# A change to a kernel

A Trainium2 kernel in raw Bass. Each change is traced through the code before it is run; then its result is given, and at the end why.

## The inputs

From the reference program:

~~~python
kernel_name = 'mk_seq_postln_d1_jaxref_r4_e3fa3f'
~~~

The reference program's inputs, by name, type and shape:

~~~text
L0_attn_x: float32 [4, 1024, 256]
L0_attn_w_wave: float32 [256, 24]
L0_attn_b_wave: float32 [24]
L0_attn_w_query: float32 [256, 128]
L0_attn_b_query: float32 [128]
L0_attn_key_weight: float32 [16]
L0_attn_w_se1: float32 [256, 64]
L0_attn_b_se1: float32 [64]
L0_attn_w_se2: float32 [64, 256]
L0_attn_b_se2: float32 [256]
L0_attn_w_out: float32 [256, 256]
L0_ffn_ln1_w: float32 [256]
L0_ffn_ln1_b: float32 [256]
L0_ffn_w_qkv: float32 [256, 768]
L0_ffn_w_proj: float32 [256, 256]
L0_ffn_ln2_w: float32 [256]
L0_ffn_ln2_b: float32 [256]
L0_ffn_gate_w: float32 [256, 8]
L0_ffn_gate_b: float32 [8]
L0_ffn_w1: float32 [8, 256, 1024]
L0_ffn_w2: float32 [8, 1024, 256]
~~~

## The kernel

This version passes the check below. Parts that the changes do not touch are left out, as marked.

~~~python
import concourse.bass as bass
from concourse import mybir
from contextlib import ExitStack
F32 = mybir.dt.float32
BF16 = mybir.dt.bfloat16
I32 = mybir.dt.int32
U16 = mybir.dt.uint16
ALU = mybir.AluOpType
ACT = mybir.ActivationFunctionType
AX = mybir.AxisListType
P = 128
B, L, C = 4, 1024, 256
TOKENS = B * L
TILES = TOKENS // P
BT = L // P
KC = C // P
# ... lines 17 to 19 left out
NW = 3 * WH + WH * POS
SE = C // 4
H, DK = 16, 16
E, HID = 8, 1024
MT = TILES + E - 1
REGION = TOKENS + P
ROW = 2 * C + 4
EPS = 1e-5
class Chain:
    def __init__(self, eng, sem, base=0):
        self.eng, self.sem, self.base, self.n = eng, sem, base, 0
# ... lines 31 to 34 left out
    def wait(self, n=None):
# ... lines 36 to 39 left out
def build(nc, io, dr):
    with ExitStack() as top:
        sems = {}
        def sem(name):
            assert name not in sems
            sems[name] = top.enter_context(nc.semaphore(name))
            return sems[name]
        def sb(ctx, name, shape, dt=F32):
            return ctx.enter_context(nc.sbuf_tensor(name, shape, dt))
        def ps(ctx, name, shape, dt=F32):
            return ctx.enter_context(nc.psum_tensor(name, shape, dt))
        ident = sb(top, "ident", [P, P])
# ... lines 52 to 69 left out
        w2 = sb(top, "w2", [P, HID // P, E, C])
        w_in = sem("experts_in")
        with ExitStack() as ctx:
            attention(nc, sem, lambda *a: sb(ctx, *a), lambda *a: ps(ctx, *a), io, dr, ident, w1, w2, w_in, proj_loads, projs_in)
        expert, at = sb(top, "expert", [1, MT], I32), sb(top, "tile_row", [1, MT], I32)
# ... lines 75 to 100 left out
def project_waves(nc, sem, sb, ps, io, ident, kw, tanhs, qk):
# ... lines 102 to 104 left out
    bias = sb("pw_bias", [P, NW])
# ... lines 106 to 108 left out
    pT = ps("pw_pT", [P, KC, L])
    pW = ps("pw_pW", [P, BT // 2, 2, C])
    w_in, x_in = sem("wave_w_in"), [sem(f"wave_x_in{i}") for i in range(2)]
    turned, evac, mm = sem("wave_x_turned"), sem("wave_xT_ready"), sem("wave_projected")
# ... lines 113 to 116 left out
    def row(a, n):
        return a.rearrange("(o n) -> o n", o=1).to_broadcast([P, n])
    with nc.Block() as block:
# ... lines 120 to 126 left out
        def _(a):
# ... lines 128 to 130 left out
            a.dma_start(bias[:, 3 * WH:NW], row(io["L0_attn_b_query"], WH * POS)).then_inc(w_in, 16)
            a.dma_start(kw[:], row(io["L0_attn_key_weight"], POS)).then_inc(w_in, 16)
            def evacuate(b):
                a.wait_ge(turned, b + 1)
                if b >= 2:
                    a.wait_ge(mm, b - 1)
                nc.scalar.copy(xT[b % 2][:, 1, :], pT[:, 1, :]).then_inc(evac, 1)
            evacuate(0)
            for b in range(B):
# ... lines 140 to 147 left out
                at = tanhs[:, b * BT:(b + 1) * BT, :, :]
                nc.scalar.activation(at[:, :, 0:3:2, :], act4[:, :, 0:3:2, :], ACT.Tanh, scale=0.5).then_inc(tanhed, 1)
                nc.scalar.activation(at[:, :, 1, :], act4[:, :, 1, :], ACT.Tanh).then_inc(tanhed, 1)
            a.wait_ge(tanhed, 2 * B)
        @block.tensor
        def _(pe):
            def turn(b):
                pe.wait_ge(x_in[b % 2], 16 * (b // 2 + 1))
                if b:
                    pe.wait_ge(evac, 2 * b)
                for k in range(KC):
                    for t in range(BT):
                        last = nc.tensor.transpose(pT[:, k, t * P:(t + 1) * P], xb[b % 2][:, t, k * P:(k + 1) * P], ident[:])
                last.then_inc(turned, 1)
            turn(0)
            pe.wait_ge(w_in, 5 * 16)
# ... lines 164 to 176 left out
        def _(dve):
            def evacuate(b):
                dve.wait_ge(turned, b + 1)
                if b >= 2:
                    dve.wait_ge(mm, b - 1)
                nc.vector.tensor_copy(xT[b % 2][:, 0, :], pT[:, 0, :]).then_inc(evac, 1)
            evacuate(0)
            dve.wait_ge(w_in, 5 * 16)
            for b in range(B):
# ... lines 186 to 190 left out
                nc.vector.tensor_tensor(pre[:].rearrange("p (s t) n -> p s t n", t=2), pW3,
                                        bias[:].unsqueeze(1).unsqueeze(1).to_broadcast([P, BT // 2, 2, NW]),
                                        ALU.add).then_inc(biased, 1)
                dve.wait_ge(silued, b + 1)
                nc.vector.tensor_tensor(prod[:].rearrange("p t (h d) -> p (t h) d", h=WH),
                                        act[:, :, 3 * WH:NW].rearrange("p t (h d) -> p t h d", h=WH),
                                        kw[:].unsqueeze(1).to_broadcast([P, BT * WH, POS]).rearrange("p (t h) d -> p t h d", h=WH),
                                        ALU.mult).then_inc(qprod, 1)
# ... lines 199 to 202 left out
def wave_normalisers(nc, sem, sb, par, tanhs, qk, dr):
# ... lines 204 to 220 left out
    consts, d, acted, asked = sem("wn_consts"), sem("wn_dve"), sem("wn_acted"), sem("wn_asked")
# ... lines 222 to 229 left out
    with nc.Block() as block:
        @block.gpsimd
        def _(pool):
            nc.gpsimd.iota(lpos[:], pattern=[[0, B], [P, BT]], base=0, channel_multiplier=1,
                           allow_small_or_imprecise_dtypes=True).then_inc(consts, 1)
            nc.gpsimd.iota(steps[:], pattern=[[1, STEPS]], base=-REACH, channel_multiplier=0,
                           allow_small_or_imprecise_dtypes=True).then_inc(consts, 1)
            nc.gpsimd.iota(ks[:], pattern=[[1, NK]], base=0, channel_multiplier=0,
                           allow_small_or_imprecise_dtypes=True).then_inc(consts, 1)
            nc.gpsimd.iota(far[:], pattern=[[-1, NK]], base=1000, channel_multiplier=0,
                           allow_small_or_imprecise_dtypes=True).then_inc(consts, 1)
        @block.vector
        def _(dve):
# ... lines 243 to 251 left out
            dve.wait_ge(consts, 4)
# ... lines 253 to 284 left out
            v.scalar_tensor_tensor(out=lnD[:], in0=Z[:], scalar=1e-8, in1=Es[:], op0=ALU.mult, op1=ALU.add).then_inc(asked, 1)
# ... lines 286 to 288 left out
        def _(a):
            a.wait_ge(asked, 1)
            nc.scalar.activation(big[:], big2[:], ACT.Exp).then_inc(acted, 1)
            nc.scalar.activation(env[:], tk[:], ACT.Exp, scale=-1.0).then_inc(acted, 1)
            a.wait_ge(asked, 2)
            nc.scalar.activation(m2[:], lnD[:], ACT.Ln).then_inc(acted, 1)
def wave_sampling(nc, sem, sb, ps, io, dr, ident, identb, par, later, later_in):
    MAGIC = 1.5 * 2.0 ** 23
    NEAR, EDGE = 2, 16
# ... lines 298 to 316 left out
    RING = 3
# ... lines 318 to 326 left out
    with ExitStack() as ctx:
# ... lines 328 to 355 left out
        with nc.Block() as block, nc.allow_non_contiguous_dma(reason="per-channel vectors"):
            @block.sync
            def _(sp):
# ... lines 359 to 365 left out
                def store(n, hq):
                    sp.wait_ge(acc_out, OUT0 + n * 2 + hq + 1)
                    sp.dma_start(outT[hq, :, bass.ds(n * (G * P), G * P)], ot[hq][:]).then_inc(ot_out[hq], 16)
# ... lines 369 to 387 left out
            def _(pool):
# ... lines 389 to 396 left out
                def unit(n, g):
                    pool.wait_ge(full, FULL0 + (n - 1) * UCH + NCH)
                    for r in range(G):
                        pool.wait_ge(kstep, KSTEP0 + (n * G + r + 1) * KSTEPS)
                        nc.gpsimd.tensor_tensor(HE[:, r, :, :, :], edges(HB[g][:], [0, QUAD], g, r), none, ALU.add).then_inc(hit_edge, 1)
                    for q in range(2):
                        pool.wait_ge(full, FULL0 + (n - 1) * UCH + NCH * (1 + QUAD * (q + 1)))
                        for r in range(G):
                            pool.wait_ge(ready, READY0 + (n * WH + QUAD * q + QUAD - 1) * G + r + 1)
                            nc.gpsimd.tensor_tensor(AE[q][:, r, :, :, :], edges(A[:], [WTOT, QUAD], g, r), none, ALU.add).then_inc(edge, 1)
# ... lines 407 to 412 left out
            def _(a):
                a.sem_inc(ready, READY0)
                a.sem_inc(acc_out, OUT0)
                def locate(n, g, r):
                    t = bass.ds(n * G + r, 1)
                    a.wait_ge(rounded, n * G + r + 1)
                    nc.scalar.activation(raw[r % 2][:, 0:width[g][r]], mrows(g, r), ACT.Identity,
                                         bias=par["mid"][:, t], scale=par["invf"][:, t]).then_inc(raw_ready, 1)
                def place(n, g, r):
                    w, t = width[g][r], bass.ds(n * G + r, 1)
                    a.wait_ge(rounded, ROUNDED0 + n * G + r + 1)
                    nc.scalar.activation(pos[r % 2][:, 0:w], step[r % 2][:, 0:w], ACT.Identity,
                                         bias=par["lpos"][:, t], scale=par["freq"][:, t]).then_inc(placed, 1)
                def exps(n, g, h):
# ... lines 427 to 429 left out
                    for r in range(G):
# ... lines 431 to 433 left out
                        nc.scalar.activation(A[:, h % QUAD, cols(g, r)], KB[g][:, cols(g, r)], ACT.Exp,
                                             bias=par["beta"][:, t, h], scale=par["alpha"][:, t, h]).then_inc(ready, 1)
# ... lines 436 to 467 left out
            def _(dve):
# ... lines 469 to 473 left out
                def steps(n, g, r, link):
                    w, k = width[g][r], n * G + r
                    t, u = bass.ds(n * G + r, 1), r % 2
                    if link == 0:
                        dve.wait_ge(raw_ready, k + 1)
                        v.tensor_scalar(step[u][:, 0:w], raw[u][:, 0:w], MAGIC, MAGIC, ALU.add, ALU.subtract).then_inc(whole, 1)
# ... lines 480 to 486 left out
                    elif link == LATER:
                        dve.wait_ge(placed, k + 1)
                        v.scalar_tensor_tensor(out=pos[u][:, 0:w], in0=pos[u][:, 0:w], scalar=par["phase"][:, t],
                                               in1=mrows(g, r), op0=ALU.add, op1=ALU.subtract).then_inc(kstep, 1)
# ... lines 491 to 501 left out
                def drain(n, g, c, h):
# ... lines 503 to 509 left out
                    else:
                        v.tensor_tensor(AT[h // QUAD][:, home(h, m[0]):home(h, m[-1]) + 1, :].rearrange("p s l -> p (s l)"),
                                        p[:, 0:len(m) * P], mask, ALU.mult).then_inc(free, 1)
# ... lines 513 to 535 left out
            def _(pe):
                pe.sem_inc(full, FULL0)
                pe.sem_inc(mm, MM0)
                def turn(n, g, h, c):
                    if c == 0 and h is None:
                        pe.wait_ge(kstep, KSTEP0 + (n + 1) * G * KSTEPS)
                    elif c == 0:
                        pe.wait_ge(ready, READY0 + (n * WH + h + 1) * G)
                    q = (c if h is None else NCH * (1 + h) + c)
                    pe.wait_ge(free, n * UCH + q + 1)
                    p, m = pA[q % RING], chunk(h, c)
                    if m[-1] >= NS:
                        if h is None:
                            pe.wait_ge(hit_edge, n * G + G)
                        else:
                            pe.wait_ge(edge, 2 * G * n + G * (h // QUAD + 1))
                    for s in m:
                        to = slice((s - m[0]) * P, (s - m[0] + 1) * P)
                        if s < NS:
                            j, r = slots[g][s]
                            at = off[g][r] + EDGE + (j - near(g, r)[0]) * P
                            hit, a = HB[g][:, at:at + P], A[:, (h or 0) % QUAD, at:at + P]
                        else:
                            hit = HE[:, s - NS, :, :, :].rearrange("p h e n -> p (h e n)")
                            a = AE[(h or 0) // QUAD][:, s - NS, :, :, :].rearrange("p h e n -> p (h e n)")
                        if h is None:
                            last = nc.tensor.transpose(p[:].bitcast(BF16)[:, to], hit, identb[:])
                        else:
                            last = nc.tensor.transpose(p[:, to], a, ident[:])
                    last.then_inc(full, 1)
                def products(n, g, hq, i):
# ... lines 567 to 577 left out
                    rs = [r for jj, r in slots[g] if jj == j]
# ... lines 579 to 606 left out
def gate_weights(sb, io):
    wse1, wse2, wout = sb("gp_wse1", [P, KC, SE]), sb("gp_wse2", [SE, KC, P]), sb("gp_wout", [P, KC, C])
    wqkv, bse1, bse2 = sb("gp_wqkv", [P, KC, 3 * C]), sb("gp_bse1", [SE, 1]), sb("gp_bse2", [P, KC])
    ln_w, ln_b = sb("gp_lnw", [P, KC]), sb("gp_lnb", [P, KC])
# ... lines 611 to 619 left out
def gate_and_project(nc, sem, sb, ps, io, dr, ident, weights, w_in):
    T = 4
    N = T * P
    CHUNKS = TOKENS // N
    PARTS = 6
    wse1, wse2, wout, wqkv, bse1, bse2, ln_w, ln_b = weights
# ... lines 626 to 628 left out
    so, res, y0, n1 = sb("gp_so", [P, T, C]), sb("gp_res", [P, T, C]), sb("gp_y0", [P, T, C]), sb("gp_n1", [P, T, C])
    st, mv = sb("gp_st", [P, T, 6]), sb("gp_mv", [P, T, 2])
    eps, power = sb("gp_eps", [P, T]), sb("gp_power", [P, T])
    seen = sb("gp_seen", [P, 1])
    ve, rs, vn, rs2 = (sb("gp_" + n, [P, T]) for n in ("ve", "rs", "vn", "rs2"))
    zT = sb("gp_zT", [P, KC, N])
# ... lines 635 to 639 left out
    o_in, x_in, ones, half = (sem("gp_" + n) for n in ("o_in", "x_in", "consts", "half_bias"))
    se1, silu1, se2, tanhed, gate, outed, silu3 = (sem("gp_" + n) for n in ("se1", "silu1", "se2", "tanh", "gated", "wout", "silu3"))
    added, stats, aggred, inv, y0d, n1d, turned, zd = (sem("gp_" + n) for n in ("added", "stats", "aggr", "rstd", "y0", "n1", "turned", "z"))
    part, hi, left, midd, lo, vd = (sem("gp_" + n) for n in ("part", "hi", "rest", "mid", "lo", "v"))
    y_out, v_out, waited = sem("gp_y_out"), sem("gp_v_out"), sem("gp_waited")
# ... lines 645 to 657 left out
    with nc.Block() as block, nc.allow_non_contiguous_dma(reason="per-channel vectors"):
        @block.sync
        def _(sp):
            def load_sums(i):
                if not isinstance(i, int) or i >= 2:
                    sp.wait_ge(se1, i)
                sp.dma_start(oT[:, bass.ds(i % 2, 1), :, :].rearrange("p o k n -> p (o k) n"), oT_d[:, :, bass.ds(i * N, N)]).then_inc(o_in, 16)
            def load_x(i):
                sp.wait_ge(added, i)
# ... lines 667 to 672 left out
            def store_v(c):
                sp.wait_ge(vd, c * 2 + 2)
                sp.dma_start(tokens(dr["v"], c), vb[:].rearrange("p t h d -> p t (h d)")).then_inc(v_out, 16)
            def chunk(i, prev):
# ... lines 677 to 684 left out
                sp.dma_start(tokens(dr["y0"], i), y0[:]).then_inc(y_out, 16)
# ... lines 686 to 706 left out
        def _(a):
            a.wait_ge(half, 1)
            def gate_in(i):
# ... lines 710 to 712 left out
                nc.scalar.activation(s1[:], p1[:], ACT.Silu, bias=bse1[:, 0:1]).then_inc(silu1, 1)
            def gate_out(i):
                if not isinstance(i, int) or i:
                    a.wait_ge(gate, i)
                for k in range(KC):
                    a.wait_ge(se2, i * KC + k + 1)
                    nc.scalar.activation(th[:, k, :], pA[:, k, :], ACT.Tanh, bias=hb2[:, k:k + 1], scale=0.5).then_inc(tanhed, 1)
            def output(i):
                a.wait_ge(outed, i + 1)
                a.wait_ge(added, i)
                nc.scalar.activation(so[:], pO[:], ACT.Silu, scale=0.5).then_inc(silu3, 1)
            def z(i):
                a.wait_ge(turned, i + 1)
                for k in range(KC):
                    nc.scalar.activation(zT[:, k, :], pA[:, k, :], ACT.Identity, bias=ln_b[:, k:k + 1],
                                         scale=ln_w[:, k:k + 1]).then_inc(zd, 1)
            def top(c, q):
# ... lines 730 to 732 left out
                a.activation(split[u][:, 0, :], pQ[q % 3][:], ACT.Copy, scale=DK ** -0.5 if q < 2 else 1.0).then_inc(hi, 1)
# ... lines 734 to 764 left out
        def _(dve):
            v = nc.vector
            dve.wait_ge(w_in, WAITS)
            v.tensor_scalar(hb2[:], bse2[:], 0.5, None, ALU.mult).then_inc(half, 1)
            def remain(c, q):
# ... lines 770 to 772 left out
                v.scalar_tensor_tensor(out=rest[u][:], in0=pQ[q % 3][:], scalar=DK ** -0.5 if q < 2 else 1.0,
                                       in1=split[u][:, 0, :], op0=ALU.mult, op1=ALU.subtract).then_inc(left, 1)
            def gate_sums(i):
# ... lines 776 to 778 left out
                v.scalar_tensor_tensor(out=gated[:], in0=th[:], scalar=1.0,
                                       in1=oT[:, bass.ds(i % 2, 1), :, :].rearrange("p o k n -> p (o k) n"), op0=ALU.add,
                                       op1=ALU.mult).then_inc(gate, 1)
            def chunk(i, prev, more):
                dve.wait_ge(silu3, i + 1)
                dve.wait_ge(x_in, i * 16 + 16)
                v.tensor_tensor(res[:], so[:], xc[:], ALU.add).then_inc(added, 1)
                dve.wait_ge(added, i + 1)
                for t in range(T):
                    v.bn_stats(st[:, t, :], res[:, t, :]).then_inc(stats, 1)
                dve.wait_ge(stats, i * T + T)
                v.tensor_copy(seen[:], st[:, T - 1, 0:1]).then_inc(waited, 1)
                for t in range(T):
                    v.bn_aggr(mv[:, t, :], st[:, t, :]).then_inc(aggred, 1)
# ... lines 793 to 795 left out
                dve.wait_ge(inv, i * INV + 2)
                if not isinstance(i, int) or i:
                    dve.wait_ge(y_out, i * 16)
                for t in range(T):
                    v.tensor_scalar(y0[:, t, :], res[:, t, :], mv[:, t, 0:1], rs[:, t:t + 1],
                                    ALU.subtract, ALU.mult).then_inc(y0d, 1)
                dve.wait_ge(inv, i * INV + INV)
                for t in range(T):
                    dve.wait_ge(y0d, i * T + t + 1)
                    v.tensor_scalar(n1[:, t, :], y0[:, t, :], rs2[:, t:t + 1], None, ALU.mult).then_inc(n1d, 1)
# ... lines 806 to 816 left out
        def _(pool):
# ... lines 818 to 822 left out
            def low(c, q):
                u = q % 2
                pool.wait_ge(midd, c * 4 + q + 1)
                g.tensor_tensor(split[u][:, 2, :], rest[u][:], split[u][:, 1, :], ALU.subtract).then_inc(lo, 1)
            def chunk(i, prev):
                c = Chain(pool, inv, i * INV)
                pool.wait_ge(aggred, i * T + T)
# ... lines 830 to 846 left out
        def _(pe):
            pe.wait_ge(w_in, WAITS)
            def parts(c, q):
                pe.wait_ge(zd, c * KC + KC)
# ... lines 851 to 873 left out
            def excite(i):
                pe.wait_ge(silu1, i + 1)
                if not isinstance(i, int) or i >= 2:
                    pe.wait_ge(zd, (i - 1) * KC)
                for k in range(KC):
                    nc.tensor.matmul(pA[:, k, :], wse2[:, k, :], s1[:], start=True, stop=True).then_inc(se2, 1)
            def chunk(i, prev, more):
# ... lines 881 to 900 left out
                pe.wait_ge(tanhed, (i + 2) * KC if more else (i + 1) * KC)
# ... lines 902 to 905 left out
                last.then_inc(turned, 1)
# ... lines 907 to 911 left out
def attention(nc, sem, sb, ps, io, dr, ident, w1, w2, w_in, later, later_in):
# ... lines 913 to 919 left out
    RING = 4
# ... lines 921 to 946 left out
    with nc.Block() as block, nc.allow_non_contiguous_dma(reason="per-channel vectors"):
# ... lines 948 to 971 left out
        def _(sp):
# ... lines 973 to 975 left out
            def load(i, u):
                b, pair = place(i, u)
                def part(d, n):
                    return d[n, bass.ds(pair * (2 * DK), 2 * DK), bass.ds(b * L, L)].rearrange("(h d) n -> d h n", d=DK)
                for n, (pq, pk) in enumerate(STACK):
                    rows = slice(n * DK, (n + 1) * DK)
                    sp.dma_start(qst[u][rows, :, :], part(dr["qs"], pq)).then_inc(ld[u], 16)
                    sp.dma_start(kst[u][rows, :, :], part(dr["ks"], pk)).then_inc(ld[u], 16)
                sp.dma_start(vst[u][:].rearrange("p t h d -> p t (h d)"),
                             dr["v"][bass.ds(b * L, L), bass.ds(pair * (4 * DK), 4 * DK)].rearrange("(t p) n -> p t n", p=P)).then_inc(v_in[u], 16)
# ... lines 986 to 997 left out
            def unit(w, i, u):
# ... lines 999 to 1002 left out
                if u % 2:
                    q, hc = u // 2, HID // P // 2
                    sp.dma_start(w1[:, q, bass.ds(i, 1), :], io["L0_ffn_w1"][bass.ds(i, 1), q * P:(q + 1) * P, :].rearrange("e p n -> p e n")).then_inc(w_in, 16)
                    sp.dma_start(w2[:, q * hc:(q + 1) * hc, bass.ds(i, 1), :],
                                 io["L0_ffn_w2"][bass.ds(i, 1), q * hc * P:(q + 1) * hc * P, :].rearrange("e (t p) n -> p t e n", p=P)).then_inc(w_in, 16)
# ... lines 1008 to 1022 left out
            sp.wait_ge(w_in, 16 * 2 * 2 * E)
# ... lines 1024 to 1045 left out
        def _(dve):
# ... lines 1047 to 1071 left out
            def normalise(w, i, u):
                dve.wait_ge(rd, w + 1)
                if u % 2 == 0:
                    dve.wait_ge(y_out[u // 2], i * 32)
                v.tensor_tensor(yn[u // 2][:, :, u % 2, :].rearrange("p t (h d) -> p t h d", h=2), pm[:, :, :, 0:DK],
                                rden[:].unsqueeze(3).to_broadcast([P, 8, 2, DK]), ALU.mult).then_inc(yd, 1)
# ... lines 1078 to 1105 left out
        def _(pe):
# ... lines 1107 to 1114 left out
            def turn_tops(w):
                pe.wait_ge(topped, w + 1)
                nc.tensor.transpose(negT, top_[:], ident[:]).then_inc(topT, 1)
# ... lines 1118 to 1129 left out
            def values(w, u, s):
# ... lines 1131 to 1133 left out
                for p in range(2):
                    for h in range(2):
                        at = (2 * p + h) * 2 * DK
# ... lines 1137 to 1177 left out
def projection_weights(sb, io):
    wp, gw, gb = sb("pg_wproj", [P, KC, C]), sb("pg_gw", [P, KC, E]), sb("pg_gb", [P, E])
    ln_w, ln_b = sb("pg_lnw", [P, KC]), sb("pg_lnb", [P, KC])
# ... lines 1181 to 1186 left out
def project_and_route(nc, sem, sb, ps, io, dr, ident, weights, w_in, expert, at):
    T = 4
    N = T * P
    CHUNKS = TOKENS // N
    INV = 2
    wp, gw, gb, ln_w, ln_b = weights
    yc, y0 = sb("pg_y", [P, T, C]), sb("pg_y0", [P, 2 * T, C])
    yT, zT = sb("pg_yT", [P, KC, N]), sb("pg_zT", [P, KC, N])
    RING = 3
# ... lines 1196 to 1203 left out
    tiles, start, base = sb("pg_tiles", [1, E]), sb("pg_start", [1, E]), sb("pg_base", [1, E])
    cum = [sb(f"pg_cum{i}", [1, E]) for i in range(2)]
    js, past, begun, owner, spot = sb("pg_js", [1, MT]), *(sb("pg_" + n, [1, MT, E]) for n in ("past", "begun", "owner", "spot"))
    exf, atf, extra, js128 = (sb("pg_" + n, [1, MT]) for n in ("exf", "atf", "extra", "js128"))
    x2, nc2 = sb("pg_x2", [P, T, C]), sb("pg_n2", [P, T, C])
    st, mv, seen = sb("pg_st", [P, T, 6]), sb("pg_mv", [P, T, 2]), sb("pg_seen", [P, 1])
    eps, power, ve, rs = (sb("pg_" + n, [P, T]) for n in ("eps", "power", "ve", "rs"))
    pY, pO, pN, pG = ps("pg_pY", [P, KC, N]), ps("pg_pO", [P, T, C]), ps("pg_pN", [P, KC, N]), ps("pg_pG", [P, T, E])
    pC = ps("pg_pC", [P, T + 1, E])
    kept, summed, numbered, hotd, counted, placed, padded, route, table = (sem("pg_" + n) for n in (
        "kept", "summed", "numbered", "hot", "counted", "placed", "padded", "route", "table"))
    sent = [sem(f"pg_sent{i}") for i in range(RING)]
    pads_sent = sem("pg_pads_sent")
    MAGIC = 1.5 * 2.0 ** 23
    y_in, consts = (sem("pg_" + n) for n in ("y_in", "consts"))
    y0_in = [sem(f"pg_y0_in{i}") for i in range(2)]
    turned, yTd, outed, added, stats, waited, aggred, inv, n2d, nT, zd, gated = (sem("pg_" + n) for n in (
        "turned", "yT", "projected", "added", "stats", "waited", "aggr", "rstd", "n2", "n2T", "zT", "gate"))
    ROUTE, PLACES, CONSTS = 5, 4, 13
    WAITS = 16 * len(weights)
    def tokens(d, i):
        return d[bass.ds(i * N, N), :].rearrange("(t p) c -> p t c", p=P)
    def skewed(eng, chunk):
        chunk(0, None, None)
        chunk(1, 0, None)
        with eng.Fori(2, CHUNKS - 1) as i:
            chunk(i, i - 1, i - 2)
        chunk(CHUNKS - 1, CHUNKS - 2, CHUNKS - 3)
        chunk(None, CHUNKS - 1, CHUNKS - 2)
        chunk(None, None, CHUNKS - 1)
    with nc.Block() as block, nc.allow_non_contiguous_dma(reason="per-channel vectors"):
        @block.sync
        def _(sp):
            def each(i, u):
                if not isinstance(i, int) or i:
                    sp.wait_ge(turned, i)
                sp.dma_start(yc[:], tokens(dr["Y"], i)).then_inc(y_in, 16)
                if not isinstance(i, int) or i >= 2:
                    sp.wait_ge(summed, i - 1)
                sp.dma_start(y0[:, u * T:(u + 1) * T, :], tokens(dr["y0"], i)).then_inc(y0_in[u], 16)
            each(0, 0)
            each(1, 1)
            with sp.Fori(1, CHUNKS // 2) as k:
# ... lines 1247 to 1249 left out
        def _(pool):
            g = nc.gpsimd
            def count(dst, pattern, base=0, channel=0):
                g.iota(dst, pattern=pattern, base=base, channel_multiplier=channel,
                       allow_small_or_imprecise_dtypes=True).then_inc(consts, 1)
            g.memset(eps[:], EPS).then_inc(consts, 1)
            g.memset(power[:], -0.5).then_inc(consts, 1)
            g.memset(ones[:], 1.0).then_inc(consts, 1)
            g.memset(padrow[:], 0.0).then_inc(consts, 1)
            pool.wait_ge(consts, 4)
            g.affine_select(out=lower[:], in_=ones[:], compare_op=ALU.is_gt, fill=0.0, base=0,
                            pattern=[[1, P]], channel_multiplier=-1).then_inc(consts, 1)
            count(back[:], [[-1, E]], base=E)
            count(next_[:], [[REGION, E]])
            count(region[:], [[REGION, E]])
            count(lane[:], [[1, 1]], channel=1)
            count(js[:], [[1, MT]])
            count(js128[:], [[P, MT]])
            count(padrow[:, 2 * C:2 * C + 1].bitcast(I32), [[1, 1]], base=TOKENS, channel=1)
            g.memset(rows[:, :, 2 * C:], 0.0).then_inc(consts, 1)
            pool.wait_ge(consts, CONSTS)
            def send(i):
# ... lines 1272 to 1274 left out
                for t in range(T):
                    pool.indirect_dma_start(out=dr["routed"], out_offset=bass.IndirectOffsetOnAxis(ap=slot[:, i * T + t:i * T + t + 1], axis=0),
                                            in_=rows[:, i % RING * T + t, :], in_offset=None).then_inc(sent[i % RING], 16)
            for i in range(CHUNKS):
                pool.wait_ge(aggred, i * T + T)
                if i:
                    pool.wait_ge(n2d, i * T)
                g.tensor_tensor(ve[:], mv[:, :, 1], eps[:], ALU.add).then_inc(inv, 1)
                pool.wait_ge(inv, i * INV + 1)
                g.tensor_tensor(rs[:], ve[:], power[:], ALU.pow).then_inc(inv, 1)
                mine_ = slice(i % RING * T, (i % RING + 1) * T)
                if i >= RING:
                    pool.wait_ge(sent[i % RING], i // RING * T * 16)
                g.tensor_tensor(rows[:, mine_, C:2 * C], x2[:], y0[:, i % 2 * T:(i % 2 + 1) * T, :], ALU.add).then_inc(summed, 1)
                for t in range(T):
                    g.iota(rows[:, i % RING * T + t, 2 * C:2 * C + 1].bitcast(I32), pattern=[[1, 1]],
# ... lines 1291 to 1296 left out
            for e in range(E):
                pool.indirect_dma_start(out=dr["routed"], out_offset=bass.IndirectOffsetOnAxis(ap=pad[:, e:e + 1], axis=0),
                                        in_=padrow[:], in_offset=None).then_inc(pads_sent, 16)
            for u in range(RING):
                pool.wait_ge(sent[u], len(range(u, CHUNKS, RING)) * T * 16)
            pool.wait_ge(pads_sent, E * 16)
        @block.scalar
        def _(a):
            def turn_out(i):
                a.wait_ge(turned, i + 1)
                if not isinstance(i, int) or i:
                    a.wait_ge(outed, i)
                a.copy(yT[:], pY[:]).then_inc(yTd, 1)
            turn_out(0)
            def chunk(i, prev, pp):
                if i is not None and not (isinstance(i, int) and i == CHUNKS - 1):
                    turn_out(i + 1)
                if prev is not None:
                    a.wait_ge(nT, prev + 1)
                    a.wait_ge(gated, prev)
                    a.wait_ge(w_in, WAITS)
                    for k in range(KC):
                        a.activation(zT[:, k, :], pN[:, k, :], ACT.Identity, bias=ln_b[:, k:k + 1],
                                     scale=ln_w[:, k:k + 1]).then_inc(zd, 1)
                if prev is not None:
                    a.wait_ge(summed, prev + 1)
                    a.wait_ge(n2d, prev * T + T)
                    a.copy(rows[:, bass.ds(prev % RING * T, T), 0:C], nc2[:]).then_inc(kept, 1)
            a.wait_ge(w_in, WAITS)
            skewed(a, chunk)
        @block.vector
        def _(dve):
            v = nc.vector
            dve.wait_ge(w_in, WAITS)
            dve.wait_ge(consts, CONSTS)
            def each_token(a):
                return a[:].unsqueeze(2).to_broadcast([P, T, E])
            def each_expert(a):
                return a[:].unsqueeze(1).to_broadcast([P, T, E])
            def route_chunk(i):
                c = Chain(dve, route, i * (ROUTE + PLACES))
                dve.wait_ge(gated, i + 1)
                c.link(v.tensor_tensor(logits[:], pG[:], each_expert(gb), ALU.add))
                c.link(v.tensor_reduce(top1[:], logits[:], AX.X, ALU.max))
                c.link(v.tensor_tensor(eq[:], logits[:], each_token(top1), ALU.is_equal))
                c.link(v.tensor_tensor(m8[:], eq[:], each_expert(back), ALU.mult))
# ... lines 1343 to 1345 left out
            def place_chunk(i, before):
                c = Chain(dve, route, i * (ROUTE + PLACES) + before)
                dve.wait_ge(counted, i + 1)
                c.link(v.tensor_tensor(place[:], pC[:, 0:T, :], each_expert(next_), ALU.add))
                c.link(v.tensor_tensor(next_[:], next_[:], pC[:, T, :], ALU.add))
                c.link(v.tensor_tensor(mine[:], place[:], hot[:], ALU.mult))
                c.link(v.reduce_sum(slotf[:], mine[:], AX.X))
                v.tensor_copy(slot[:, bass.ds(i * T, T)], slotf[:]).then_inc(placed, 1)
                assert c.n == PLACES
            def chunk(i, prev, pp):
                if i is not None:
                    dve.wait_ge(outed, i + 1)
                    dve.wait_ge(y0_in[0], (i // 2 + 1) * 16)
                    if not isinstance(i, int) or i:
                        dve.wait_ge(y0_in[1], (i + 1) // 2 * 16)
                    dve.wait_ge(summed, i)
                    if not isinstance(i, int) or i:
                        dve.wait_ge(n2d, i * T)
                    v.tensor_tensor(x2[:], pO[:], y0[:, bass.ds(i % 2 * T, T), :], ALU.add).then_inc(added, 1)
                    dve.wait_ge(added, i + 1)
                    for t in range(T):
                        v.bn_stats(st[:, t, :], x2[:, t, :]).then_inc(stats, 1)
                    dve.wait_ge(stats, i * T + T)
                    v.tensor_copy(seen[:], st[:, T - 1, 0:1]).then_inc(waited, 1)
                    for t in range(T):
                        v.bn_aggr(mv[:, t, :], st[:, t, :]).then_inc(aggred, 1)
                if i is not None:
                    dve.wait_ge(inv, i * INV + INV)
                    dve.wait_ge(nT, i)
                    dve.wait_ge(kept, i)
                    for t in range(T):
                        v.tensor_scalar(nc2[:, t, :], x2[:, t, :], mv[:, t, 0:1], rs[:, t:t + 1],
                                        ALU.subtract, ALU.mult).then_inc(n2d, 1)
# ... lines 1379 to 1382 left out
            skewed(dve, chunk)
            c = Chain(dve, table)
            dve.wait_ge(placed, CHUNKS)
            v.tensor_scalar(padf[:], next_[:], lane[:], None, ALU.add).then_inc(padded, 1)
            dve.wait_ge(padded, 1)
            v.tensor_copy(pad[:], padf[:]).then_inc(padded, 1)
            c.link(v.tensor_tensor(tiles[:], next_[0:1, :], region[0:1, :], ALU.subtract))
            c.link(v.tensor_scalar(tiles[:], tiles[:], 1.0 / P, 127.0 / P - 0.5 + 1.0 / 256, ALU.mult, ALU.add))
            c.link(v.tensor_scalar(tiles[:], tiles[:], MAGIC, MAGIC, ALU.add, ALU.subtract))
            c.link(v.tensor_copy(cum[0][:], tiles[:]))
            w, n = 0, 1
            while n < E:
                c.did(v.tensor_copy(cum[1 - w][:, 0:n], cum[w][:, 0:n]))
                c.link(v.tensor_tensor(cum[1 - w][:, n:], cum[w][:, n:], cum[w][:, :E - n], ALU.add))
                w, n = 1 - w, 2 * n
            def each_tile(a):
                return a[:].unsqueeze(1).to_broadcast([1, MT, E])
            def for_experts(a):
                return a[:].unsqueeze(2).to_broadcast([1, MT, E])
            c.link(v.tensor_tensor(start[:], cum[w][:], tiles[:], ALU.subtract))
            c.did(v.tensor_tensor(past[:], for_experts(js), each_tile(cum[w]), ALU.is_ge))
            c.link(v.tensor_tensor(begun[:], for_experts(js), each_tile(start), ALU.is_ge))
            c.link(v.tensor_scalar(start[:], start[:], -float(P), None, ALU.mult))
            c.link(v.tensor_tensor(base[:], start[:], region[0:1, :], ALU.add))
            c.did(v.tensor_tensor(owner[:], begun[:], past[:], ALU.subtract))
            c.link(v.tensor_tensor(spot[:], for_experts(js128), each_tile(base), ALU.add))
            c.link(v.tensor_tensor(spot[:], spot[:], owner[:], ALU.mult))
            c.did(v.reduce_sum(atf[:], spot[:], AX.X))
            c.did(v.reduce_sum(exf[:], past[:], AX.X))
            c.link(v.tensor_scalar(extra[:], past[:, :, E - 1], next_[0:1, E - 1:E], None, ALU.mult))
            c.link(v.tensor_tensor(atf[:], atf[:], extra[:], ALU.add))
            c.link(v.tensor_scalar(exf[:], exf[:], float(E - 1), None, ALU.min))
            c.did(v.tensor_copy(at[:], atf[:]))
            c.link(v.tensor_copy(expert[:], exf[:]))
        @block.tensor
        def _(pe):
            pe.wait_ge(w_in, WAITS)
            pe.wait_ge(consts, CONSTS)
            def turn(i):
                pe.wait_ge(y_in, i * 16 + 16)
                if not isinstance(i, int) or i:
                    pe.wait_ge(yTd, i)
                for t in range(T):
                    for k in range(KC):
                        last = nc.tensor.transpose(pY[:, k, t * P:(t + 1) * P], yc[:, t, k * P:(k + 1) * P], ident[:])
                last.then_inc(turned, 1)
            turn(0)
            def chunk(i, prev, pp):
                if i is not None:
                    pe.wait_ge(yTd, i + 1)
                    pe.wait_ge(added, i)
                    for t in range(T):
                        for k in range(KC):
                            last = nc.tensor.matmul(pO[:, t, :], yT[:, k, t * P:(t + 1) * P], wp[:, k, :],
                                                    start=(k == 0), stop=(k == KC - 1))
                    last.then_inc(outed, 1)
                if i is not None and not (isinstance(i, int) and i == CHUNKS - 1):
                    turn(i + 1)
                if prev is not None:
                    pe.wait_ge(zd, prev * KC)
                    pe.wait_ge(n2d, prev * T + T)
                    for t in range(T):
                        for k in range(KC):
                            last = nc.tensor.transpose(pN[:, k, t * P:(t + 1) * P], nc2[:, t, k * P:(k + 1) * P], ident[:])
                    last.then_inc(nT, 1)
                if pp is not None:
                    pe.wait_ge(hotd, pp + 1)
                    for t in range(T):
                        for b in range(t):
                            nc.tensor.matmul(pC[:, t, :], ones[:], hot[:, b, :], start=(b == 0), stop=False)
                        nc.tensor.matmul(pC[:, t, :], lower[:], hot[:, t, :], start=(t == 0), stop=True)
                    for t in range(T):
                        last = nc.tensor.matmul(pC[:, T, :], ones[:], hot[:, t, :], start=(t == 0), stop=(t == T - 1))
                    last.then_inc(counted, 1)
                if prev is not None:
                    pe.wait_ge(zd, prev * KC + KC)
                    if pp is not None:
                        pe.wait_ge(hotd, prev)
                    for t in range(T):
                        for k in range(KC):
                            last = nc.tensor.matmul(pG[:, t, :], zT[:, k, t * P:(t + 1) * P], gw[:, k, :],
                                                    start=(k == 0), stop=(k == KC - 1))
                    last.then_inc(gated, 1)
# ... lines 1466 to 1505 stand in the diff
            g = nc.gpsimd
            g.memset(eps[:], EPS).then_inc(consts, 1)
            g.memset(power[:], -0.5).then_inc(consts, 1)
            pool.wait_ge(consts, 2)
            for j in range(MT):
                if j >= 2:
                    pool.wait_ge(sent[j % 2], j // 2 * 16)
                pool.wait_ge(aggred, j + 1)
                if j:
                    pool.wait_ge(outd, j)
                g.tensor_tensor(ve[:], mv[:, 1:2], eps[:], ALU.add).then_inc(inv, 1)
                pool.wait_ge(inv, 2 * j + 1)
                g.tensor_tensor(rs[:], ve[:], power[:], ALU.pow).then_inc(inv, 1)
                pool.wait_ge(outd, j + 1)
                pool.indirect_dma_start(out=out, out_offset=bass.IndirectOffsetOnAxis(ap=res[:, j % RES, C:C + 1].bitcast(I32), axis=0),
                                        in_=xo[:, j % OUTS, :], in_offset=None, bounds_check=TOKENS - 1,
                                        oob_is_err=False).then_inc(sent[j % 2], 16)
            for u in range(2):
                pool.wait_ge(sent[u], len(range(u, MT, 2)) * 16)
        @block.scalar
        def _(a):
# ... lines 1527 to 1607 stand in the diff
    "qs": ([3, C, TOKENS], BF16),
    "ks": ([3, C, TOKENS], BF16),
    "v": ([TOKENS, H * 2 * DK], F32),
    "Y": ([TOKENS, C], F32),
    "routed": ([E * REGION, ROW], F32),
}
_INS = ["L0_attn_x", "L0_attn_w_wave", "L0_attn_b_wave", "L0_attn_w_query", "L0_attn_b_query", "L0_attn_key_weight",
        "L0_attn_w_se1", "L0_attn_b_se1", "L0_attn_w_se2", "L0_attn_b_se2", "L0_attn_w_out",
        "L0_ffn_ln1_w", "L0_ffn_ln1_b", "L0_ffn_w_qkv", "L0_ffn_w_proj", "L0_ffn_ln2_w", "L0_ffn_ln2_b",
        "L0_ffn_gate_w", "L0_ffn_gate_b", "L0_ffn_w1", "L0_ffn_w2"]
def kernel(**inputs):
    import numpy as _np
    import concourse.bacc as _bacc
    from concourse.bass_utils import run_bass_kernel_spmd as _run
    nc = _bacc.Bacc("TRN2", target_bir_lowering=False, num_devices=1)
    arrays, io = {}, {}
    for name in _INS:
        a = _np.ascontiguousarray(inputs[name])
        arrays[f"in_{name}"] = a
        io[name] = nc.dram_tensor(f"in_{name}", list(a.shape), mybir.dt.from_np(a.dtype), kind="ExternalInput").ap()
    io["out"] = nc.dram_tensor("out_0", [B, L, C], F32, kind="ExternalOutput").ap()
    dr = {n: nc.dram_tensor(f"scratch_{n}", shape, dt, kind="Internal").ap() for n, (shape, dt) in SCRATCH.items()}
    build(nc, io, dr)
    r = _run(nc, [arrays], core_ids=[0])
    return r.results[0]["out_0"]
~~~

## The check

Each version is built for the chip and then run in the instruction-level simulator with its race detector on. The run must end, and the outputs must be finite and agree with the reference within bounds. A version can fail by a data race, a semaphore race, a deadlock, NaN or inf, wrong values, a read of memory that it has not written, or a refusal by the build. The simulator fills memory that was never written with NaN and refuses most reads of bytes that still belong to an earlier tile.

## Change 1, to the kernel above

~~~diff
--- before.py
+++ after.py
@@ -1466,40 +1466,40 @@
             skewed(pe, chunk)
 def experts(nc, sem, sb, ps, io, dr, ident, w1, w2, expert, at):
     HC = HID // P
+    Q = 32
     ln_w, ln_b = sb("ex_lnw", [P, KC]), sb("ex_lnb", [P, KC])
     RES, OUTS = 8, 4
-    z = sb("ex_z", [P, C])
+    z = [sb(f"ex_z{i}", [P, C]) for i in range(2)]
     res = sb("ex_res", [P, RES, ROW - C])
     x, xo, st, mv, seen = sb("ex_x", [P, C]), sb("ex_out", [P, OUTS, C]), sb("ex_st", [P, 6]), sb("ex_mv", [P, 2]), sb("ex_seen", [P, 1])
     eps, power, ve, rs = (sb("ex_" + n, [P, 1]) for n in ("eps", "power", "ve", "rs"))
-    zT = sb("ex_zT", [P, KC, P])
-    hs, hT = sb("ex_h", [P, HID]), sb("ex_hT", [P, HC, P])
-    pZ, pH, pT, pY = ps("ex_pZ", [P, KC, P]), ps("ex_pH", [P, HID]), ps("ex_pT", [P, HC, P]), ps("ex_pY", [P, C])
-    w_in, z_in, turned, zd, up, gelu, hturned, hTd, down, added = (sem("ex_" + n) for n in (
-        "w_in", "z_in", "turned", "zT", "up", "gelu", "h_turned", "hT", "down", "added"))
-    res_in, consts, stats, waited, aggred, inv, outd = (sem("ex_" + n) for n in ("res_in", "consts", "stats", "waited", "aggr", "rstd", "out"))
+    zT = [sb(f"ex_zT{i}", [P, KC, P]) for i in range(2)]
+    hs, hT = ([sb(f"ex_{n}{i}", [P, HC, P]) for i in range(2)] for n in ("h", "hT"))
+    pZ = [ps(f"ex_pZ{i}", [P, KC, 2 * P]) for i in range(2)]
+    pH, pY = ps("ex_pH", [P, HID]), [ps(f"ex_pY{i}", [P, 2 * C]) for i in range(2)]
+    w_in, turned, zd, up, gelu, hTd, down, added = (sem("ex_" + n) for n in (
+        "w_in", "turned", "zT", "up", "gelu", "hT", "down", "added"))
+    z_in = [sem(f"ex_z_in{i}") for i in range(2)]
+    res_in = [sem(f"ex_res_in{i}") for i in range(2)]
+    consts, stats, waited, aggred, inv, outd = (sem("ex_" + n) for n in ("consts", "stats", "waited", "aggr", "rstd", "out"))
     sent = [sem(f"ex_sent{i}") for i in range(2)]
     out = io["out"].rearrange("b l c -> (b l) c")
-    def skewed(eng, tile):
-        tile(0, None, True)
-        tile(1, 0, True)
-        with eng.Fori(2, MT - 1) as j:
-            tile(j, j - 1, True)
-        tile(MT - 1, MT - 2, False)
-        tile(None, MT - 1, False)
     with nc.Block() as block, nc.allow_non_contiguous_dma(reason="per-channel vectors"):
         @block.sync
         def _(sp):
+            def load(j):
+                row = sp.value_load(at[0:1, j:j + 1], min_val=0, max_val=E * REGION - P)
+                if j >= 2:
+                    sp.wait_ge(turned, j - 1)
+                    sp.wait_ge(res_in[j % 2], j // 2 * 16)
+                sp.dma_start(z[j % 2][:], dr["routed"][bass.ds(row, P), 0:C]).then_inc(z_in[j % 2], 16)
+                if j >= RES:
+                    sp.wait_ge(sent[j % 2], (j - RES) // 2 * 16 + 16)
+                sp.dma_start(res[:, j % RES, :], dr["routed"][bass.ds(row, P), C:ROW]).then_inc(res_in[j % 2], 16)
+            load(0)
             sp.dma_start(ln_w[:], io["L0_ffn_ln2_w"].rearrange("(k p) -> p k", p=P)).then_inc(w_in, 16)
             sp.dma_start(ln_b[:], io["L0_ffn_ln2_b"].rearrange("(k p) -> p k", p=P)).then_inc(w_in, 16)
-            def load(j):
-                row = sp.value_load(at[0:1, bass.ds(j, 1)], min_val=0, max_val=E * REGION - P)
-                if not isinstance(j, int) or j:
-                    sp.wait_ge(turned, j)
-                sp.dma_start(z[:], dr["routed"][bass.ds(row, P), 0:C]).then_inc(z_in, 16)
-                sp.dma_start(res[:, bass.ds(j % RES, 1), :].rearrange("p o c -> p (o c)"), dr["routed"][bass.ds(row, P), C:ROW]).then_inc(res_in, 16)
-            load(0)
-            with sp.Fori(1, MT) as j:
+            for j in range(1, MT):
                 load(j)
         @block.gpsimd
         def _(pool):
@@ -1527,81 +1527,93 @@
             a.wait_ge(w_in, 32)
             def norm(j):
                 a.wait_ge(turned, j + 1)
-                a.wait_ge(up, j)
+                if j >= 2:
+                    a.wait_ge(up, j - 1)
                 for k in range(KC):
-                    a.activation(zT[:, k, :], pZ[:, k, :], ACT.Identity, bias=ln_b[:, k:k + 1], scale=ln_w[:, k:k + 1]).then_inc(zd, 1)
-            def tile(j, prev, more):
-                if j is not None:
-                    a.wait_ge(up, j + 1)
-                    a.wait_ge(hturned, j)
-                    a.activation(hs[:], pH[:], ACT.Gelu_apprx_tanh).then_inc(gelu, 1)
-                if more:
+                    a.activation(zT[j % 2][:, k, :], pZ[j % 2][:, k, 0:P], ACT.Identity, bias=ln_b[:, k:k + 1],
+                                 scale=ln_w[:, k:k + 1]).then_inc(zd, 1)
+            norm(0)
+            for j in range(MT):
+                a.wait_ge(up, j + 1)
+                if j >= 2:
+                    a.wait_ge(hTd, j - 1)
+                a.activation(hs[j % 2][:].rearrange("p c n -> p (c n)"), pH[:], ACT.Gelu_apprx_tanh).then_inc(gelu, 1)
+                if j + 1 < MT:
                     norm(j + 1)
-            norm(0)
-            skewed(a, tile)
         @block.vector
         def _(dve):
             v = nc.vector
-            def tile(j, prev, more):
-                if prev is not None:
-                    dve.wait_ge(down, prev + 1)
-                    dve.wait_ge(res_in, prev * 16 + 16)
-                    if not isinstance(prev, int) or prev:
-                        dve.wait_ge(outd, prev)
-                    v.tensor_tensor(x[:], pY[:], res[:, bass.ds(prev % RES, 1), 0:C].rearrange("p o c -> p (o c)"), ALU.add).then_inc(added, 1)
-                    dve.wait_ge(added, prev + 1)
-                    v.bn_stats(st[:], x[:]).then_inc(stats, 1)
-                    dve.wait_ge(stats, prev + 1)
-                    v.tensor_copy(seen[:], st[:, 0:1]).then_inc(waited, 1)
-                    v.bn_aggr(mv[:], st[:]).then_inc(aggred, 1)
-                if j is not None:
-                    dve.wait_ge(hturned, j + 1)
-                    if prev is not None:
-                        dve.wait_ge(down, j)
-                    v.tensor_copy(hT[:], pT[:]).then_inc(hTd, 1)
-                if prev is not None:
-                    dve.wait_ge(inv, prev * 2 + 2)
-                    v.tensor_scalar(xo[:, bass.ds(prev % OUTS, 1), :].rearrange("p o c -> p (o c)"), x[:], mv[:, 0:1], rs[:],
-                                    ALU.subtract, ALU.mult).then_inc(outd, 1)
-            skewed(dve, tile)
+            def turn_h(j, lanes):
+                u = j % 2
+                if 0 in lanes:
+                    dve.wait_ge(gelu, j + 1)
+                    if j >= 2:
+                        dve.wait_ge(down, j - 1)
+                for q in lanes:
+                    for b in range(P // Q):
+                        last = v.transpose(hT[u][b * Q:(b + 1) * Q, :, q * Q:(q + 1) * Q], hs[u][q * Q:(q + 1) * Q, :, b * Q:(b + 1) * Q])
+                if P // Q - 1 in lanes:
+                    last.then_inc(hTd, 1)
+            def add(j):
+                dve.wait_ge(down, j + 1)
+                dve.wait_ge(res_in[j % 2], j // 2 * 16 + 16)
+                if j:
+                    dve.wait_ge(outd, j)
+                v.tensor_tensor(x[:], pY[j % 2][:, 0:C], res[:, j % RES, 0:C], ALU.add).then_inc(added, 1)
+                dve.wait_ge(added, j + 1)
+                v.bn_stats(st[:], x[:]).then_inc(stats, 1)
+                dve.wait_ge(stats, j + 1)
+                v.tensor_copy(seen[:], st[:, 0:1]).then_inc(waited, 1)
+                if j:
+                    dve.wait_ge(inv, j * 2)
+                v.bn_aggr(mv[:], st[:]).then_inc(aggred, 1)
+            def normalise(j):
+                dve.wait_ge(inv, j * 2 + 2)
+                if j >= OUTS:
+                    dve.wait_ge(sent[j % 2], (j - OUTS) // 2 * 16 + 16)
+                v.tensor_scalar(xo[:, j % OUTS, :], x[:], mv[:, 0:1], rs[:], ALU.subtract, ALU.mult).then_inc(outd, 1)
+            for j in range(MT + 2):
+                if j < MT:
+                    turn_h(j, range(0, 2))
+                if j >= 2:
+                    add(j - 2)
+                if j < MT:
+                    turn_h(j, range(2, 4))
+                if j >= 2:
+                    normalise(j - 2)
         @block.tensor
         def _(pe):
             def turn(j):
-                pe.wait_ge(z_in, j * 16 + 16)
-                pe.wait_ge(zd, j * KC)
+                pe.wait_ge(z_in[j % 2], j // 2 * 16 + 16)
+                if j >= 2:
+                    pe.wait_ge(zd, (j - 1) * KC)
                 for k in range(KC):
-                    last = nc.tensor.transpose(pZ[:, k, :], z[:, k * P:(k + 1) * P], ident[:])
+                    last = nc.tensor.transpose(pZ[j % 2][:, k, 0:P], z[j % 2][:, k * P:(k + 1) * P], ident[:])
                 last.then_inc(turned, 1)
             def which(j):
-                return pe.value_load(expert[0:1, bass.ds(j, 1)], min_val=0, max_val=E - 1)
-            def tile(j, prev, more):
-                if j is not None:
+                return pe.value_load(expert[0:1, j:j + 1], min_val=0, max_val=E - 1)
+            turn(0)
+            for j in range(MT + 2):
+                if j < MT:
                     e = which(j)
                     pe.wait_ge(zd, j * KC + KC)
-                    pe.wait_ge(gelu, j)
+                    if j:
+                        pe.wait_ge(gelu, j)
                     for n in range(HID // 512):
                         for k in range(KC):
-                            last = nc.tensor.matmul(pH[:, n * 512:(n + 1) * 512], zT[:, k, :],
+                            last = nc.tensor.matmul(pH[:, n * 512:(n + 1) * 512], zT[j % 2][:, k, :],
                                                     w1[:, k, bass.ds(e, 1), n * 512:(n + 1) * 512], start=(k == 0), stop=(k == KC - 1))
                     last.then_inc(up, 1)
-                if more:
+                if j + 1 < MT:
                     turn(j + 1)
-                if prev is not None:
-                    e = which(prev)
-                    pe.wait_ge(hTd, prev + 1)
-                    if j is None or not isinstance(j, int) or prev:
-                        pe.wait_ge(added, prev)
+                if j >= 2:
+                    e = which(j - 2)
+                    pe.wait_ge(hTd, j - 1)
+                    if j >= 4:
+                        pe.wait_ge(added, j - 3)
                     for c in range(HC):
-                        last = nc.tensor.matmul(pY[:], hT[:, c, :], w2[:, c, bass.ds(e, 1), :], start=(c == 0), stop=(c == HC - 1))
+                        last = nc.tensor.matmul(pY[j % 2][:, 0:C], hT[j % 2][:, c, :], w2[:, c, bass.ds(e, 1), :], start=(c == 0), stop=(c == HC - 1))
                     last.then_inc(down, 1)
-                if j is not None:
-                    pe.wait_ge(gelu, j + 1)
-                    pe.wait_ge(hTd, j)
-                    for c in range(HC):
-                        last = nc.tensor.transpose(pT[:, c, :], hs[:, c * P:(c + 1) * P], ident[:])
-                    last.then_inc(hturned, 1)
-            turn(0)
-            skewed(pe, tile)
 SCRATCH = {
     "outT": ([C, TOKENS], F32),
     "y0": ([TOKENS, C], F32),
~~~

### Trace

1. The diff in order. (a) Constants: Q = 32 is new. z, zT, hs and hT become pairs, with hs as [P, HC, P]. pZ becomes two [P, KC, 256] tensors and pY two [P, 512]; pT and `hturned` go. z_in and res_in become pairs. (b) `skewed` is removed. (c) SP: `load` is unrolled with new waits. (d) ACT: `norm` and the Gelu alternate buffers. (e) DVE: PE transposes plus a copy become `turn_h` with `v.transpose`; `add` and `normalise` run two tiles late. (f) PE: up(j), turn(j+1), down(j-2), with MT + 2 trips.

2. Sizes. MT = 32 + 8 - 1 = 39. One pZ is 2*256*4 = 2048 bytes, one bank. pH is 4096 bytes, two banks. One pY is 512*4, one bank. The total is 2 + 2 + 2 = 6 of 8 banks. Each half of pH (`n * 512`) fills one bank, so its start flag clears only its own group. The two transposes of a tile share a bank but accumulate nothing. SBUF grows by z 1, zT 1, hs 4 and hT 4 KiB, so 10 KiB. The experts' tensors come to about 34 KiB beside 128 KiB of w1 and w2. Lines 52 to 69 are left out, so the exact total cannot be formed; nothing printed brings it near 208 KiB.

3. Names: `ex_h0`, `ex_hT0`, `ex_z_in0` and the like are distinct, and `sem` asserts uniqueness. The semaphore count grows by two and loses `h_turned`: net one.

4. SP and z. load(0) and load(1) fill z[0] and z[1] without waits. load(2) waits for turned >= 1, so turn(0) has read z[0]. load(38) waits for turned >= 37, which is turn(36). PE waits for z_in[j % 2] at j//2*16 + 16: 16 for tiles 0 and 1, 320 for tile 38 (the twentieth even tile). Could a later load's increments meet an earlier wait? load(j) is issued after turned >= j - 1, behind PE's wait for tile j - 2, so each z_in has one DMA outstanding. This matters because the Trainium skill's DMA page says that two DMAs in flight on one semaphore make an intermediate count meaningless.

5. res. At j = 2, `sp.wait_ge(res_in[j % 2], j // 2 * 16)` needs 16, so res load 0 has landed before res load 2 is issued on that semaphore. Slot reuse: load(8) waits for sent[0] >= 16, the send of tile 0. load(9) needs sent[1] >= 16, and load(38) needs sent[0] >= 256, the sixteenth even send, tile 30. A send follows outd, which follows the add that read the slot. Both readers, DVE and the indirect DMA, are covered.

6. Can that wait stall the chain? Tile 0's send needs DVE's trip 2, hence gelu(2) and z loads 0 to 3, far before load(8). Every later load(j) needs only the send of j - 8, whose processing needs tiles up to about j - 6. No cycle.

7. PE and ACT on pZ and zT. turn(j) overwrites pZ[j % 2] after zd >= (j-1)*KC, exactly norms 0 to j - 2. norm(j) overwrites zT[j % 2] after up >= j - 1, so up(j-2) has read it. At j = 2: zd >= 2, up >= 1. While ACT reads pZ[j % 2], PE may write the other pZ, a different bank, so no collision.

8. pH and hs. up(j) waits for gelu >= j before overwriting pH. Gelu(j) waits for up >= j + 1 and, from j = 2, hTd >= j - 1, meaning all transposes of tile j - 2 are finished. hs as [P, HC, P] viewed "p (c n)" is contiguous in the order of pH's columns.

9. The DVE transpose. For q = 1, b = 2 the input is hs[32:64, :, 64:96], shape [32, 8, 32], and the output is hT[64:96, :, 32:64], also [32, 8, 32]. The DVE transposes 32x32 blocks independently, as the skill's VectorE page states; each c is one block of the stream, so hT[64+p, c, 32+f] = hs[32+f, c, 64+p]. The pairs q, b in 0..3 cover all 16 blocks, so hT[:, c, :] holds features by tokens, which the down matmul takes as lhsT. The operands are SBUF, fp32, with starts at multiples of 32. For fp32 blocks and an output in another quadrant the Trainium skill states no prohibition; its held() rule only delays. Its hang rule needs two SBUF tensor inputs, and a transpose has one.

10. Is one hTd increment enough? Lanes 0 and 1 do not meet `if P // Q - 1 in lanes`; lanes 2 and 3 do, so hTd rises once a tile, on q = 3, b = 3. The earlier blocks precede it on DVE, which is strict FIFO with a flush after each op. Nothing on DVE reads hT. The gelu wait in the first half also covers the second.

11. hT and pY reuse. turn_h(j) waits for down >= j - 1, so down(j-2) has read hT[j % 2]. PE's trip j writes pY[j % 2] for tile j - 2 after hTd >= j - 1; at j = 4 it needs added >= 1, the add of tile 0, the last user of pY[0]. At j = 40 it needs added >= 37, tile 36. `add(j)` waits for down >= j + 1 on the same parity. PE and DVE otherwise touch different pY banks.

12. Statistics. `add(j)` waits for outd >= j before overwriting x. `bn_aggr` waits for inv >= 2j, so the pool's ve and rs of tile j - 1 are done with mv; normalise(j-1) is covered by outd. st's former reader is ordered through aggred, the pool and inv. rs(j) on the pool waits for outd >= j. xo: normalise(4) waits for sent[0] >= 16, tile 0's send; normalise(38) needs sent[0] >= 288, tile 34.

13. Deadlock by trips. DVE's trip j needs down(j-2); PE reaches it in trip j after up(j) and turn(j+1), needing hTd >= j - 1 and added >= j - 3, both from DVE's trip j - 2 or earlier. Gelu(j) needs up(j). In the tail, trips 39 and 40 do tiles 37 and 38 with no turn_h or up. The pool waits for outd >= j + 1 and DVE for sends four tiles back. The chain always moves.

14. Register loads are unrolled: 39 on SP, 78 on PE. Bacc allocates registers, and each value is last used within its trip. The printed lines do not show a limit being hit.

15. Weighing: no unordered access, no cycle and no missing write was found. The riskiest new access is hT, overwritten by DVE while PE reads; `dve.wait_ge(down, j - 1)` closes it. What is left is the builder's acceptance of the 3-D fp32 transposes and of the register loads. The forecast is a pass.

Verdict before the run: it passes the check (chance of passing: 80 in 100).

### Result

The version passed the check. It also gave the right result on a Trainium2 chip.

## Why change 1 passed

A near version failed with a semaphore race:

~~~text
SemaphoreRace: Pool (I-12761) increments semaphore 238:ex_sent0 from 16 to 32 and is not ordered after SP (I-19198)'s wait for it >= 16, which can be met by Pool (I-12743) (incremented it to 16) and also by this update: on hardware the wait may pass after either.
~~~

From that version to this one:

~~~diff
--- before.py
+++ after.py
@@ -1481,5 +1481,6 @@
         "w_in", "turned", "zT", "up", "gelu", "hT", "down", "added"))
     z_in = [sem(f"ex_z_in{i}") for i in range(2)]
-    res_in, consts, stats, waited, aggred, inv, outd = (sem("ex_" + n) for n in ("res_in", "consts", "stats", "waited", "aggr", "rstd", "out"))
+    res_in = [sem(f"ex_res_in{i}") for i in range(2)]
+    consts, stats, waited, aggred, inv, outd = (sem("ex_" + n) for n in ("consts", "stats", "waited", "aggr", "rstd", "out"))
     sent = [sem(f"ex_sent{i}") for i in range(2)]
     out = io["out"].rearrange("b l c -> (b l) c")
@@ -1491,8 +1492,9 @@
                 if j >= 2:
                     sp.wait_ge(turned, j - 1)
+                    sp.wait_ge(res_in[j % 2], j // 2 * 16)
                 sp.dma_start(z[j % 2][:], dr["routed"][bass.ds(row, P), 0:C]).then_inc(z_in[j % 2], 16)
                 if j >= RES:
                     sp.wait_ge(sent[j % 2], (j - RES) // 2 * 16 + 16)
-                sp.dma_start(res[:, j % RES, :], dr["routed"][bass.ds(row, P), C:ROW]).then_inc(res_in, 16)
+                sp.dma_start(res[:, j % RES, :], dr["routed"][bass.ds(row, P), C:ROW]).then_inc(res_in[j % 2], 16)
             load(0)
             sp.dma_start(ln_w[:], io["L0_ffn_ln2_w"].rearrange("(k p) -> p k", p=P)).then_inc(w_in, 16)
@@ -1507,4 +1509,6 @@
             pool.wait_ge(consts, 2)
             for j in range(MT):
+                if j >= 2:
+                    pool.wait_ge(sent[j % 2], j // 2 * 16)
                 pool.wait_ge(aggred, j + 1)
                 if j:
@@ -1553,5 +1557,5 @@
             def add(j):
                 dve.wait_ge(down, j + 1)
-                dve.wait_ge(res_in, j * 16 + 16)
+                dve.wait_ge(res_in[j % 2], j // 2 * 16 + 16)
                 if j:
                     dve.wait_ge(outd, j)
~~~

The easiest place to break is the semaphore `sent[j % 2]`, which the sends of all tiles of one parity share. The change adds waiters on it: SP waits `sp.wait_ge(sent[j % 2], (j - RES) // 2 * 16 + 16)` before refilling a `res` slot, and DVE has a like wait before reusing `xo`. Each treats a count of 16 as "tile 0's send is done".

That reading holds because Pool runs `if j >= 2: pool.wait_ge(sent[j % 2], j // 2 * 16)` before it issues send j. Send 2 is issued only after `sent[0]` has reached 16, so each semaphore has one send outstanding. The line stands unaltered in the kernel before the change.

The near version lacked it. The repair also splits `res_in` by parity and makes SP wait on it, but the message does not name that semaphore. Without Pool's wait nothing kept sends 0 and 2 from being in flight together, since `normalise(2)` has no wait on `sent`. The message names I-12761 raising `ex_sent0` from 16 to 32 and SP's wait for 16, which either update can meet. SP's wait is likely that of `load(8)`, the printed SP wait with value 16 on that semaphore.

The rule comes from the message, and the Trainium skill's DMA page gives the mechanism: a later DMA's early engine increments can fill an earlier DMA's count, so it asks for one semaphore per in-flight slot. Harm on a chip from the near version: not run.

The trace in hindsight. The forecast was right, but for part of the reason. Step 4 applied the rule of one outstanding DMA to `z_in`; step 5, "load(8) needs sent[0] >= 16, the send of tile 0", and step 12 used counts of `sent` without asking whether two sends could share one, and neither quoted Pool's wait. Step 15 named `hT` as riskiest; the near run points to `sent`.

Recounted values hold: 256 for tile 30, 288 for tile 34, 320 for `z_in`, 39 and 78 register loads. Step 2's "about 34 KiB" recounts from the printed shapes to about 33 KiB, with no effect on its conclusion. Step 10 leaned on a "flush after each op", which the VectorE page says is no visibility fence.

Step 2's space total rested on left-out lines and step 14 on unseen register limits; the build settles both, and the result settles the 3-D fp32 transposes.

To carry over. When a change adds waits on a DMA completion semaphore that several transfers share, check that each transfer on that semaphore which a wait does not count is ordered after the full count of those it does count, or after that wait.
